# A change to a kernel

A Trainium2 kernel in raw Bass. Each change is traced through the code before it is run; then its result is given, and at the end why.

## The inputs

From the reference program:

~~~python
kernel_name = 'mk_macaron_d1_jaxref_r8_44c463'
~~~

The reference program's inputs, by name, type and shape:

~~~text
L0_attn_x: float32 [8, 256, 128]
L0_attn_w_qkv: float32 [3072, 128]
L0_attn_w_fproj: float32 [64, 32]
L0_attn_b_fproj: float32 [64]
L0_attn_w_out: float32 [128, 1024]
L0_attn_b_out: float32 [128]
L0_ffn_wg: float32 [64, 128]
L0_ffn_shared_w1: float32 [768, 128]
L0_ffn_shared_w2: float32 [128, 384]
L0_ffn_expert_w1: float32 [64, 768, 128]
L0_ffn_expert_w2: float32 [64, 128, 384]
~~~

## The kernel

This version passes the check below. Parts that the changes do not touch are left out, as marked.

~~~python
from contextlib import ExitStack
import numpy as np
import concourse.bass as bass
from concourse import mybir
F32 = mybir.dt.float32
BF16 = mybir.dt.bfloat16
I32 = mybir.dt.int32
U32 = mybir.dt.uint32
ALU = mybir.AluOpType
ACT = mybir.ActivationFunctionType
AX = mybir.AxisListType
P = 128
BATCH, SEQ, DIM = 8, 256, 128
TOKENS = BATCH * SEQ
TILES = TOKENS // P
TPB = SEQ // P
HEADS, DH, FREQS = 16, 64, 16
INNER = HEADS * DH
PAIRS = HEADS // 2
SCALE = DH ** -0.5
EXPERTS, TOPK, FFN, CAPACITY = 64, 8, 384, 160
# ... lines 22 to 26 left out
GT = GE * CAPACITY // P
GW = GE * CAPACITY
STEP_GROUPS = 2
STEP_EXPERTS = STEP_GROUPS * GE
STEPS = EXPERTS // STEP_EXPERTS
# ... lines 32 to 37 stand in the diff
EPS_F32 = float(np.finfo(np.float32).eps)
# ... lines 39 to 45 stand in the diff
        def sb(name, shape, dt=F32):
            return ctx.enter_context(nc.sbuf_tensor(f"{tag}_{name}", shape, dt))
        def sem(name):
            return ctx.enter_context(nc.semaphore(f"{tag}_{name}"))
# ... lines 50 to 56 stand in the diff
        xn_stored = sem("xn_stored")
        with ExitStack() as rctx:
            def rsb(name, shape, dt=F32):
                return rctx.enter_context(nc.sbuf_tensor(f"{tag}_{name}", shape, dt))
            def rsem(name):
                return rctx.enter_context(nc.semaphore(f"{tag}_{name}"))
            xn = rsb("xn", [P, TILES, DIM])
            xnT = rsb("xnT", [P, TOKENS])
            sq = half_shared
            st = rsb("st", [P, 4, TILES])
            pexp = rsb("pexp", [P, TILES])
# ... lines 68 to 95 left out
            dv = rsem("dv")
            sqd = rsem("sqd")
            rstd = rsem("rstd")
            exped = rsem("exped")
            tps = rsem("tps")
# ... lines 101 to 112 left out
            LOGB, RANKB, TRB, HB, OB, INVB = 0, 0, 2, 2, 6, 7
# ... lines 114 to 117 left out
            with nc.Block() as block:
                @block.sync
                def _(sp):
                    sp.dma_start(shsb[:, :], shw).then_inc(w_in, 16)
                    sp.dma_start(wgsb[:, :], wg).then_inc(w_in, 16)
                    for e in range(STEP_EXPERTS):
                        sp.dma_start(ring[:, e, :], wexp[e]).then_inc(w_landed[e], 16)
                    sp.wait_ge(dv, 6)
                    sp.dma_start(xn_dram.rearrange("(t p) d -> p t d", p=P), xn[:, :, :]).then_inc(xn_stored, 16)
                    y0 = ydram.rearrange("(c p r) d -> c p (r d)", p=P, r=TOPK)
                    for c in range(TILES):
                        sp.dma_start(y0[c], zeros[:, :]).then_inc(zeroed, 16)
                    sp.wait_ge(w_in, 32)
                @block.gpsimd
                def _(pool):
                    nc.gpsimd.memset(pexp[:, :], -0.5).then_inc(pconst, 1)
                    nc.gpsimd.memset(pre[:, :, 0:8, :], 0.0).then_inc(pconst, 1)
                    nc.gpsimd.iota(rowc[:, :, :].rearrange("p t k -> p (t k)"), [[1, TILES * TOPK]], base=0,
                                   channel_multiplier=0, allow_small_or_imprecise_dtypes=True).then_inc(pconst, 1)
                    pool.wait_ge(pconst, 1)
                    pool.wait_ge(dv, 5)
                    nc.gpsimd.tensor_tensor(st[:, 3, :], st[:, 2, :], pexp[:, :], ALU.pow).then_inc(rstd, 1)
                    for c in range(FC * BLOCKS):
                        b, f = c // FC, c % FC
                        pool.wait_ge(sh_c, c + 1)
                        nc.gpsimd.tensor_tensor(hid[:, b % 2, f, :], hid[:, b % 2, f, :], sil[:, c % 2, :],
                                                ALU.mult).then_inc(sh_a, 1)
                @block.vector
                def _(v):
                    n = [0]
                    def step(ins):
                        n[0] += 1
                        ins.then_inc(dv, 1)
                        v.wait_ge(dv, n[0])
                    def bc(ap, m):
                        return ap.unsqueeze(2).to_broadcast([P, TILES, m])
# ... lines 154 to 156 left out
                    v.wait_ge(sqd, 1)
                    step(nc.vector.tensor_reduce(st[:, 1, :], sq[:, :, :], AX.X, ALU.add))
                    step(nc.vector.tensor_scalar(st[:, 2, :], st[:, 1, :], 1.0 / DIM, EPS_LN, ALU.mult, ALU.add))
                    v.wait_ge(rstd, 1)
                    step(nc.vector.tensor_tensor(xn[:, :, :], xn[:, :, :], bc(st[:, 3, :], DIM), ALU.mult))
                    for c in range(BLOCKS):
                        v.wait_ge(tps, c + 1)
                        nc.vector.tensor_copy(xnT[:, c * BLK:(c + 1) * BLK], ps[:, TRB + c, :]).then_inc(tsb, 1)
# ... lines 165 to 172 left out
                    for t in range(TILES):
                        last = nc.vector.max(top[:, t, :], gate[:, t, :])
                    step(last)
                    for t in range(TILES):
                        last = nc.vector.max_index(topi[:, t, :], top[:, t, :], gate[:, t, :])
                    step(last)
                    step(nc.vector.tensor_copy(topf[:, :, :], topi[:, :, :]))
                    for t in range(TILES):
                        last = nc.vector.match_replace(work[:, t, :], top[:, t, :], gate[:, t, :], -1.0)
# ... lines 182 to 196 left out
                    for q in range(QUARTERS):
                        v.wait_ge(topr_in, q + 1)
                        last = nc.vector.tensor_tensor(
# ... lines 200 to 226 left out
                    with v.Fori(0, OT) as i:
                        for h in range(2):
# ... lines 229 to 235 left out
                            nc.vector.tensor_tensor(oh_m[:, h, :, :], iota_c[:, :, :], bk(lo_t[:, 1, :, :], COLS),
                                                    ALU.is_equal).then_inc(dv, 1)
                            v.wait_ge(dv, base + t + 1)
                            nc.vector.tensor_tensor(oh_c[:, h, 0:COLS, :], oh_m[:, h, :, :],
                                                    tokp1[:, :].unsqueeze(1).to_broadcast([P, COLS, TOPK]), ALU.mult)
                            nc.vector.tensor_tensor(oh_c[:, h, COLS:, :], oh_m[:, h, :, :],
                                                    bk(rowc[:, bass.ds(t, 1), :], COLS), ALU.mult).then_inc(oh, 1)
# ... lines 243 to 260 left out
                def _(pe):
                    nc.tensor.matmul(ps[:, INVB, 0:2 * COLS], zeros[:, 0:P // 2].bitcast(BF16),
                                     zeros[:, 0:COLS].bitcast(BF16), start=True, stop=True).then_inc(inv, 2)
                    pe.wait_ge(dv, 6)
                    for t in range(TILES):
                        mm = nc.tensor.transpose(ps[:, TRB + t // 4, (t % 4) * P:(t % 4 + 1) * P], xn[:, t, :],
                                                 ident[:, :])
                        if t % 4 == 3:
                            mm.then_inc(tps, 1)
# ... lines 270 to 276 left out
                    def up(c):
                        b, f, h = c // FC, c % FC, c % 2
                        if c == 0:
                            pe.wait_ge(tsb, BLOCKS)
# ... lines 281 to 322 left out
                def _(act):
                    act.wait_ge(dv, 3)
                    nc.scalar.activation(sq[:, :, :], xn[:, :, :], ACT.Square).then_inc(sqd, 1)
                    act.wait_ge(dv, 8)
                    nc.scalar.activation(gate[:, :, :], work[:, :, :], ACT.Exp).then_inc(exped, 1)
                    def repeat(q):
                        act.wait_ge(dv, 14)
                        nc.scalar.copy(
                            topr[:, :, :, :].rearrange("p t k e -> p (t k) e")[:, q * QC:(q + 1) * QC],
                            topf[:, :, :].rearrange("p t k -> p (t k)")[:, q * QC:(q + 1) * QC].unsqueeze(
                                2).to_broadcast([P, QC, EXPERTS])).then_inc(topr_in, 1)
# ... lines 334 to 337 left out
                    act.wait_ge(dv, 4)
                    for c in range(FC * BLOCKS):
# ... lines 340 to 346 left out
                        nc.scalar.copy(hid[:, b % 2, f, :], ps[:, HB + 2 * (c % 2), :]).then_inc(sh_c, 1)
# ... lines 348 to 352 left out
        with ExitStack() as ectx:
            def esb(name, shape, dt=F32):
                return ectx.enter_context(nc.sbuf_tensor(f"{tag}_{name}", shape, dt))
            def esem(name):
                return ectx.enter_context(nc.semaphore(f"{tag}_{name}"))
# ... lines 358 to 366 left out
            passed = esem("passed")
# ... lines 368 to 380 left out
            XB, HB, OB, GB = 0, 2, 6, 7
            with nc.Block() as block:
                @block.sync
                def _(sp):
                    with sp.Fori(1, STEPS) as i:
                        for e in range(STEP_EXPERTS):
                            sp.wait_ge(ob, STEP_EXPERTS * (i - 1) + e + 1)
                            sp.dma_start(ring[:, e, :], wexp[bass.ds(STEP_EXPERTS * i + e, 1), :, :].rearrange(
                                "e p c -> (e p) c")).then_inc(w_landed[e], 16)
                @block.gpsimd
                def _(pool):
                    def gather(i, g):
# ... lines 393 to 395 left out
                        nc.gpsimd.tensor_copy(tk[:, g, :], take[:, bass.ds(G * GT, GT)]).then_inc(tk_in, 1)
                        pool.wait_ge(tk_in, G + 1)
                        pool.sem_inc(passed, 1)
                        for s in range(GT):
                            nc.gpsimd.indirect_dma_start(
                                xg[:, g, s, :], None, xn_dram, bass.IndirectOffsetOnAxis(tk[:, g, s:s + 1], 0),
                                bounds_check=TOKENS - 1, oob_is_err=False).then_inc(got[g], 16)
                    def scatter(i, g):
# ... lines 404 to 406 left out
                        nc.gpsimd.tensor_copy(pt[:, g, :], put[:, bass.ds(G * GT, GT)]).then_inc(pt_in, 1)
                        pool.wait_ge(pt_in, G + 1)
                        pool.wait_ge(og_s, 2 * G + 2)
                        pool.sem_inc(passed, 1)
# ... lines 411 to 431 left out
                def _(pe):
# ... lines 433 to 472 left out
                    def step(i, first, last):
                        for e in range(STEP_EXPERTS):
                            g, r = e // GE, e % GE
                            if r == 2 and not (last and g == SG - 1):
                                turn_in(*((i, g + 1) if g < SG - 1 else (i + 1, 0)))
                            if e < STEP_EXPERTS - 1:
                                up(i, e + 1)
                            elif not last:
                                up(i + 1, 0)
                            down(i, e)
                            if r in (0, 1) and not (first and g == 0):
                                turn_out(*((i, g - 1) if g else (i - 1, SG - 1)), r)
# ... lines 485 to 494 left out
                def _(act):
# ... lines 496 to 515 left out
                    def step(i, first, last):
                        for e in range(STEP_EXPERTS):
                            g, r = e // GE, e % GE
                            if r == 2 and not (last and g == SG - 1):
                                group_in(*((i, g + 1) if g < SG - 1 else (i + 1, 0)))
                            if e < STEP_EXPERTS - 1:
                                silu(i, e + 1)
                            elif not last:
                                silu(i + 1, 0)
                            if r in (0, 1) and not (first and g == 0):
                                group_out(*((i, g - 1) if g else (i - 1, SG - 1)), r)
# ... lines 527 to 536 left out
                def _(v):
                    nc.vector.tensor_tensor(x[:, :, :], x[:, :, :], half_shared[:, :, :], ALU.add)
                    def product(i, e):
# ... lines 540 to 542 left out
                        nc.vector.tensor_tensor(hid[:, e % 2, :], sil[:, e % 2, :],
                                                ps[:, HB + 2 * (e % 2), 0:FC * CAPACITY], ALU.mult).then_inc(ac, 1)
# ... lines 545 to 551 left out
                    def step(i, first, last):
                        for e in range(STEP_EXPERTS):
                            if e < STEP_EXPERTS - 1:
                                product(i, e + 1)
                            elif not last:
                                product(i + 1, 0)
                            output(i, e)
                    product(0, 0)
                    step(0, True, False)
                    step(1, False, False)
# ... lines 562 to 606 stand in the diff
        def sb(name, shape, dt=F32):
            return ctx.enter_context(nc.sbuf_tensor(f"at_{name}", shape, dt))
        def sem(name):
            return ctx.enter_context(nc.semaphore(f"at_{name}"))
        QKW = 2 * P
        wq_sb = sb("wqkv", [P, PAIRS, 3 * P])
        wo_sb = sb("wout", [P, PAIRS, DIM])
        wf_sb = sb("wf", [2 * FREQS, QKW])
        four_sb = sb("four", [2 * FREQS, SEQ])
        bf_sb = sb("bf", [P, QKW])
        bo_sb = sb("bo", [P, DIM])
# ... lines 618 to 693 stand in the diff
        qT = sb("qT", [P, 2, SEQ])
        kT = sb("kT", [P, 2, 2, SEQ])
        nmax = sb("nmax", [P, 2, 2, TPB])
        rsum = sb("rsum", [P, 2, 2, TPB])
        rinv = sb("rinv", [P, 2, 2, TPB])
# ... lines 699 to 705 stand in the diff
        vev, tq = sem("vev"), sem("tq")
        qkev = sem("qkev")
        sc, mx, ex = sem("sc"), sem("mx"), sem("ex")
        rc, pn = sem("rc"), sem("pn")
        pt, pte = sem("pt"), sem("pte")
        pv, oev = sem("pv"), sem("oev")
        op, res, z = sem("op"), sem("res"), sem("z")
        QB, VB, TB, SB, PB, OB = 0, 1, 2, 3, 5, 7
        AHEAD = 3
        def pair(b, p, ahead):
            return (b, p + ahead) if p + ahead < PAIRS else (b + 1, p + ahead - PAIRS)
        def earlier(b, p, back):
# ... lines 718 to 737 stand in the diff
                    pool.wait_ge(fadd, u + 1)
                    nc.gpsimd.tensor_tensor(m1[:, p % 2, :], m1[:, p % 2, :],
                                            fenc[:, :, :].rearrange("p t c -> p (t c)"), ALU.add).then_inc(msum, 1)
                def batch(b, last):
# ... lines 742 to 751 stand in the diff
                batch(0, False)
                with pool.Fori(1, BATCH - 1) as b:
                    batch(b, False)
# ... lines 755 to 761 stand in the diff
                        mm = nc.tensor.matmul(ps[:, QB, t * QKW:(t + 1) * QKW], xs[:, t * P:(t + 1) * P],
# ... lines 763 to 772 stand in the diff
                    after(pe, qkev, u)
                    for half in range(2):
                        for t in range(TPB):
                            mm = nc.tensor.transpose(ps[:, TB, half * SEQ + t * P:half * SEQ + (t + 1) * P],
                                                     m1[:, p % 2, t * QKW + half * P:t * QKW + (half + 1) * P],
# ... lines 778 to 797 left out
                def values(b, p):
                    u = PAIRS * b + p
                    pe.wait_ge(vev, u + 1)
# ... lines 801 to 816 left out
                def batch(b, first, last):
                    for p in range(PAIRS):
                        scores(b, p, 0)
                        scores(b, p, 1)
                        if there(b, p, -1, first, last):
                            turn(*pair(b, p, 1))
                        if there(b, p, 1, first, last):
                            turn_p(*earlier(b, p, 1), 0)
# ... lines 825 to 832 stand in the diff
                            qkv(b + 1, p + AHEAD - PAIRS, xnext)
                        if p == 1 and not first:
                            pe.wait_ge(res, b)
                        if there(b, p, 1, first, last):
# ... lines 837 to 845 stand in the diff
                    batch(b, False, False)
                batch(BATCH - 1, False, True)
                for h in range(2):
                    turn_p(BATCH - 1, PAIRS - 1, h)
                values(BATCH - 1, PAIRS - 1)
                project(BATCH - 1)
            @block.vector
            def _(v):
                def rotate(b, p):
# ... lines 855 to 860 left out
                    nc.vector.tensor_tensor(
                        m2[:, p % 2, :].rearrange("p (h s i) -> p h s i", h=4 * TPB, s=2), q[:, :, ::-1, :],
                        sin[:, :, :].rearrange("p t (h s i) -> p (t h) s i", h=4, s=2), ALU.mult).then_inc(rope, 1)
                def maximum(b, p, h):
                    u = PAIRS * b + p
                    v.wait_ge(sc, 2 * u + h + 1)
                    nc.vector.tensor_reduce(nmax[:, p % 2, h, :], ps[:, SB + h, :].rearrange("p (t k) -> p t k", t=TPB),
                                            AX.X, ALU.max, negate=True).then_inc(mx, 1)
                def normalise(b, p, h):
                    u = PAIRS * b + p
                    v.wait_ge(ex, 2 * u + h + 1)
                    nc.vector.reciprocal(rinv[:, p % 2, h, :], rsum[:, p % 2, h, :]).then_inc(rc, 1)
                    v.wait_ge(rc, 2 * u + h + 1)
                    for t in range(TPB):
# ... lines 875 to 886 stand in the diff
                        maximum(b, p, 0)
                        maximum(b, p, 1)
                        normalise(b, p, 0)
# ... lines 890 to 901 stand in the diff
                def take_v(b, p):
                    u = PAIRS * b + p
                    act.wait_ge(vp, u + 1)
# ... lines 905 to 910 stand in the diff
                    after(act, sc, 2 * (u - 1))
                    nc.scalar.copy(qT[:, p % 2, :], ps[:, TB, 0:SEQ])
                    for h in range(2):
                        r = slice(h * DH, (h + 1) * DH)
                        mm = nc.scalar.copy(kT[r, p % 2, h, :], ps[r, TB, SEQ:])
# ... lines 916 to 925 left out
                def take_p(b, p, h):
# ... lines 927 to 929 left out
                    nc.scalar.copy(pT[:, h, :, :].rearrange("p j q -> p (j q)"), ps[:, PB + h, :]).then_inc(pte, 1)
                def take_o(b, p):
# ... lines 932 to 935 left out
                    nc.scalar.copy(oT[:, p, :], ps[:, OB, 0:SEQ]).then_inc(oev, 1)
                def batch(b, first, last):
                    for p in range(PAIRS):
                        if there(b, p, 2, first, last):
                            take_o(*earlier(b, p, 2))
                        exps(b, p, 0)
                        if there(b, p, -1, first, last):
                            take_qk(*pair(b, p, 1))
# ... lines 944 to 952 stand in the diff
                take_qk(0, 0)
                batch(0, True, False)
                with act.Fori(1, BATCH - 1) as b:
                    batch(b, False, False)
                batch(BATCH - 1, False, True)
# ... lines 958 to 961 left out
def build(nc, t, out):
    with ExitStack() as ctx:
        def sb(name, shape, dt=F32):
            return ctx.enter_context(nc.sbuf_tensor(name, shape, dt))
        ps = ctx.enter_context(nc.psum_tensor("ps", [P, 8, BLK], F32))
        x = sb("x", [P, TILES, DIM])
        ident = sb("ident", [P, P])
# ... lines 969 to 971 left out
        before = sb("before", [P, P], BF16)
# ... lines 973 to 975 left out
        xn_dram = nc.dram_tensor("xn_rows", [TOKENS, DIM], F32, kind="Internal").ap()
        y_dram = [nc.dram_tensor(f"y_rows{i}", [YROWS, DIM], F32, kind="Internal").ap() for i in range(2)]
        x_in = ctx.enter_context(nc.semaphore("x_in"))
        c0 = ctx.enter_context(nc.semaphore("c0"))
        with nc.Block() as block:
            @block.sync
            def _(sp):
                sp.dma_start(x[:, :, :], t["x"].rearrange("(t p) d -> p t d", p=P)).then_inc(x_in, 16)
                sp.wait_ge(x_in, 16)
            @block.vector
            def _(v):
                nc.vector.memset(zeros[:, :], 0.0)
                nc.vector.memset(ones_bf[:, :], 1.0)
            @block.gpsimd
            def _(pool):
                nc.gpsimd.memset(ident[:, :], 1.0).then_inc(c0, 1)
                nc.gpsimd.memset(before[:, :], 1.0).then_inc(c0, 1)
                nc.gpsimd.iota(iota_e[:, :], [[1, EXPERTS]], base=0, channel_multiplier=0,
                               allow_small_or_imprecise_dtypes=True)
                nc.gpsimd.iota(iota_p[:, :, :], [[1, P], [0, TOPK]], base=0, channel_multiplier=0,
                               allow_small_or_imprecise_dtypes=True)
                nc.gpsimd.iota(iota_c[:, :, :], [[1, COLS], [0, TOPK]], base=0, channel_multiplier=0,
                               allow_small_or_imprecise_dtypes=True)
                nc.gpsimd.iota(tokp1[:, :], [[0, TOPK]], base=1, channel_multiplier=1,
                               allow_small_or_imprecise_dtypes=True)
                pool.wait_ge(c0, 2)
                nc.gpsimd.affine_select(out=ident[:, :], in_=ident[:, :], compare_op=ALU.is_equal, fill=0.0, base=0,
                                        pattern=[[-1, P]], channel_multiplier=1)
                nc.gpsimd.affine_select(out=before[:, :], in_=before[:, :], compare_op=ALU.is_gt, fill=0.0, base=0,
# ... lines 1005 to 1014 stand in the diff
    ang = np.repeat(pos * freqs.astype(np.float32), 2, axis=1)
    sin, cos = np.sin(ang), np.cos(ang)
    sign = np.where(np.arange(DH) < DH // 2, -1.0, 1.0).astype(np.float32)
    pf = pos * np.arange(1, FREQS + 1, dtype=np.float32)
    four = np.concatenate([np.sin(pf), np.cos(pf)], axis=1).T
    def tile(a):
        a = a.reshape(TPB, P, DH).transpose(1, 0, 2).astype(np.float32)
        return np.concatenate([np.float32(SCALE) * a] * 2 + [a] * 2, axis=2)
    return tile(cos), tile(sin * sign), np.ascontiguousarray(four).astype(np.float32)
def kernel(L0_attn_x, L0_attn_w_qkv, L0_attn_w_fproj, L0_attn_b_fproj, L0_attn_w_out, L0_attn_b_out, L0_ffn_wg,
# ... lines 1025 to 1031 stand in the diff
    wqkv = np.asarray(L0_attn_w_qkv).reshape(3, PAIRS, P, DIM).transpose(3, 1, 0, 2).reshape(DIM, PAIRS, 3 * P)
    wout = np.asarray(L0_attn_w_out).T.reshape(PAIRS, P, DIM).transpose(1, 0, 2)
    wf = np.asarray(L0_attn_w_fproj).T
    bf = np.asarray(L0_attn_b_fproj)
# ... lines 1036 to 1043 stand in the diff
        "bo": np.broadcast_to(np.asarray(L0_attn_b_out), (P, DIM)),
        "cos": cos, "sin": sin, "four": four,
    }
    arrays = {n: np.ascontiguousarray(a) for n, a in arrays.items()}
    nc = bacc.Bacc("TRN2", target_bir_lowering=False, num_devices=1)
    t = {n: nc.dram_tensor(f"in_{n}", a.shape, mybir.dt.from_np(a.dtype), kind="ExternalInput").ap()
# ... lines 1050 to 1054 left out
~~~

## The check

Each version is built for the chip and then run in the instruction-level simulator with its race detector on. The run must end, and the outputs must be finite and agree with the reference within bounds. A version can fail by a data race, a semaphore race, a deadlock, NaN or inf, wrong values, a read of memory that it has not written, or a refusal by the build. The simulator fills memory that was never written with NaN and refuses most reads of bytes that still belong to an earlier tile.

## Change 1, to the kernel above

~~~diff
--- before.py
+++ after.py
@@ -32,6 +32,7 @@
 BLK = 512
 BLOCKS = TOKENS // BLK
 YROWS = TOKENS * TOPK
+YB = 2
 RANK_CAP = 240.0
 FAR = 32768.0
 EPS_LN = 1e-5
@@ -39,7 +40,7 @@
 def after(eng, sem, count):
     if not isinstance(count, int) or count > 0:
         eng.wait_ge(sem, count)
-def ffn(nc, x, consts, w, ydram, xn_dram, ps, tag, out_dram=None):
+def experts(nc, x, wk, consts, w, ydram, xn_dram, ps, tag):
     wexp, shw, wg = w
     ident, iota_e, iota_p, iota_c, before, ones_bf, tokp1, zeros = consts
     with ExitStack() as ctx:
@@ -50,7 +51,6 @@
         ring = sb("ring", [P, STEP_EXPERTS, WCOLS])
         take = sb("take", [P, COLS], I32)
         put = sb("put", [P, COLS], I32)
-        wk = sb("wk", [P, TILES, TOPK])
         w_landed = [sem(f"w_landed{i}") for i in range(STEP_EXPERTS)]
         half_shared = sb("half_shared", [P, TILES, DIM])
         zeroed = sem("zeroed")
@@ -562,45 +562,38 @@
                     with v.Fori(2, STEPS - 1) as i:
                         step(i, False, False)
                     step(STEPS - 1, False, True)
-        with ExitStack() as cctx:
-            YB = 4
-            yt = cctx.enter_context(nc.sbuf_tensor(f"{tag}_yt", [P, 2, YB, TOPK * DIM], F32))
-            y_in = [cctx.enter_context(nc.semaphore(f"{tag}_y_in{q}")) for q in range(2)]
-            summed = cctx.enter_context(nc.semaphore(f"{tag}_summed"))
-            stored = cctx.enter_context(nc.semaphore(f"{tag}_stored"))
-            ysrc = ydram.rearrange("(c p r) d -> c p (r d)", p=P, r=TOPK)
-            QS = TILES // YB
-            with nc.Block() as block:
-                @block.sync
-                def _(sp):
-                    for q in range(QS):
-                        if q >= 2:
-                            sp.wait_ge(summed, TOPK * (q - 1))
-                        sp.dma_start(yt[:, q % 2, :, :], ysrc[q * YB:(q + 1) * YB].rearrange("c p w -> p c w")
-                                     ).then_inc(y_in[q % 2], 16)
-                    if out_dram is not None:
-                        dst = out_dram.rearrange("(t p) d -> p t d", p=P)
-                        for q in range(QS):
-                            sp.wait_ge(summed, TOPK * (q + 1))
-                            sp.dma_start(dst[:, q * YB:(q + 1) * YB, :], x[:, q * YB:(q + 1) * YB, :]
-                                         ).then_inc(stored, 16)
-                        sp.wait_ge(stored, 16 * QS)
-                @block.vector
-                def _(v):
-                    n = 0
-                    for q in range(QS):
-                        v.wait_ge(y_in[q % 2], 16 * (q // 2 + 1))
-                        for k in range(TOPK):
-                            if k:
-                                v.wait_ge(summed, n)
-                            for j in range(YB):
-                                t = q * YB + j
-                                last = nc.vector.scalar_tensor_tensor(
-                                    x[:, t, :], yt[:, q % 2, j, k * DIM:(k + 1) * DIM], wk[:, t, k:k + 1],
-                                    x[:, t, :], ALU.mult, ALU.add)
-                            n += 1
-                            last.then_inc(summed, 1)
-def attention(nc, x, attn_w, consts, ps):
+def weighted_sum(nc, x, wk, ydram, out_dram):
+    with ExitStack() as ctx:
+        yt = ctx.enter_context(nc.sbuf_tensor("ws_yt", [P, TILES, TOPK * DIM], F32))
+        y_in = [ctx.enter_context(nc.semaphore(f"ws_y_in{q}")) for q in range(TILES // YB)]
+        summed = ctx.enter_context(nc.semaphore("ws_summed"))
+        stored = ctx.enter_context(nc.semaphore("ws_stored"))
+        ysrc = ydram.rearrange("(c p r) d -> p c (r d)", p=P, r=TOPK)
+        dst = out_dram.rearrange("(t p) d -> p t d", p=P)
+        with nc.Block() as block:
+            @block.sync
+            def _(sp):
+                for q in range(TILES // YB):
+                    sp.dma_start(yt[:, q * YB:(q + 1) * YB, :], ysrc[:, q * YB:(q + 1) * YB, :]).then_inc(y_in[q], 16)
+                for q in range(TILES // YB):
+                    sp.wait_ge(summed, TOPK * (q + 1))
+                    sp.dma_start(dst[:, q * YB:(q + 1) * YB, :], x[:, q * YB:(q + 1) * YB, :]).then_inc(stored, 16)
+                sp.wait_ge(stored, 16 * (TILES // YB))
+            @block.vector
+            def _(v):
+                n = 0
+                for q in range(TILES // YB):
+                    v.wait_ge(y_in[q], 16)
+                    for k in range(TOPK):
+                        if k:
+                            v.wait_ge(summed, n)
+                        for t in range(q * YB, (q + 1) * YB):
+                            last = nc.vector.scalar_tensor_tensor(
+                                x[:, t, :], yt[:, t, k * DIM:(k + 1) * DIM], wk[:, t, k:k + 1], x[:, t, :],
+                                ALU.mult, ALU.add)
+                        n += 1
+                        last.then_inc(summed, 1)
+def attention(nc, x, wk, ydram, attn_w, consts, ps):
     wqkv, wout, wf, bf, bo, tabs, four = attn_w
     ident = consts[0]
     with ExitStack() as ctx:
@@ -618,76 +611,14 @@
         cos = sb("cos", [P, TPB, QKW])
         sin = sb("sin", [P, TPB, QKW])
         fenc = sb("fenc", [P, TPB, QKW])
-        xall = sb("xall", [P, TOKENS])
         xcur = sb("xcur", [P, SEQ])
         xnext = sb("xnext", [P, SEQ])
-        loaded = sem("loaded")
-        ready = sem("ready")
-        with ExitStack() as lctx:
-            xn = lctx.enter_context(nc.sbuf_tensor("at_xn", [P, TILES, DIM], F32))
-            sq = lctx.enter_context(nc.sbuf_tensor("at_sq", [P, TILES, DIM], F32))
-            st = lctx.enter_context(nc.sbuf_tensor("at_st", [P, 4, TILES], F32))
-            pexp = lctx.enter_context(nc.sbuf_tensor("at_pexp", [P, TILES], F32))
-            dv, sqd, rstd, tps, fe = (lctx.enter_context(nc.semaphore(f"at_{q}"))
-                                      for q in ("dv", "sqd", "rstd", "tps", "fe"))
-            with nc.Block() as block:
-                @block.sync
-                def _(sp):
-                    for dst, src in ((wq_sb[:, :, :], wqkv), (wo_sb[:, :, :], wout), (wf_sb[:, :], wf),
-                                     (four_sb[:, :], four), (bf_sb[:, :], bf), (bo_sb[:, :], bo),
-                                     (cos[:, :, :], tabs[0]), (sin[:, :, :], tabs[1])):
-                        sp.dma_start(dst, src).then_inc(loaded, 16)
-                    sp.wait_ge(loaded, 128)
-                @block.gpsimd
-                def _(pool):
-                    nc.gpsimd.memset(pexp[:, :], -0.5).then_inc(ready, 1)
-                    pool.wait_ge(ready, 1)
-                    pool.wait_ge(dv, 5)
-                    nc.gpsimd.tensor_tensor(st[:, 3, :], st[:, 2, :], pexp[:, :], ALU.pow).then_inc(rstd, 1)
-                @block.vector
-                def _(v):
-                    n = [0]
-                    def step(ins):
-                        n[0] += 1
-                        ins.then_inc(dv, 1)
-                        v.wait_ge(dv, n[0])
-                    def bc(ap):
-                        return ap.unsqueeze(2).to_broadcast([P, TILES, DIM])
-                    step(nc.vector.tensor_reduce(st[:, 0, :], x[:, :, :], AX.X, ALU.add))
-                    step(nc.vector.tensor_scalar(st[:, 0, :], st[:, 0, :], 1.0 / DIM, None, ALU.mult))
-                    step(nc.vector.tensor_tensor(xn[:, :, :], x[:, :, :], bc(st[:, 0, :]), ALU.subtract))
-                    v.wait_ge(sqd, 1)
-                    step(nc.vector.tensor_reduce(st[:, 1, :], sq[:, :, :], AX.X, ALU.add))
-                    step(nc.vector.tensor_scalar(st[:, 2, :], st[:, 1, :], 1.0 / DIM, EPS_LN, ALU.mult, ALU.add))
-                    v.wait_ge(rstd, 1)
-                    step(nc.vector.tensor_tensor(xn[:, :, :], xn[:, :, :], bc(st[:, 3, :]), ALU.mult))
-                    v.wait_ge(loaded, 128)
-                    nc.vector.tensor_tensor(x[:, :, :], x[:, :, :],
-                                            bo_sb[:, :].unsqueeze(1).to_broadcast([P, TILES, DIM]), ALU.add)
-                    v.wait_ge(fe, 1)
-                    step(nc.vector.tensor_tensor(fenc[:, :, :], ps[:, 0, :].rearrange("p (t c) -> p t c", t=TPB),
-                                                 bf_sb[:, :].unsqueeze(1).to_broadcast([P, TPB, QKW]), ALU.add))
-                    step(nc.vector.tensor_scalar(fenc[:, :, 0:P], fenc[:, :, 0:P], SCALE, None, ALU.mult))
-                    for c in range(BLOCKS):
-                        v.wait_ge(tps, c + 1)
-                        nc.vector.tensor_copy(xall[:, c * BLK:(c + 1) * BLK], ps[:, 2 + c, :])
-                @block.scalar
-                def _(act):
-                    act.wait_ge(dv, 3)
-                    nc.scalar.activation(sq[:, :, :], xn[:, :, :], ACT.Square).then_inc(sqd, 1)
-                @block.tensor
-                def _(pe):
-                    pe.wait_ge(loaded, 128)
-                    for t in range(TPB):
-                        mm = nc.tensor.matmul(ps[:, 0, t * QKW:(t + 1) * QKW], four_sb[:, t * P:(t + 1) * P],
-                                              wf_sb[:, :], start=True, stop=True)
-                    mm.then_inc(fe, 1)
-                    pe.wait_ge(dv, 6)
-                    for t in range(TILES):
-                        mm = nc.tensor.transpose(ps[:, 2 + t // 4, (t % 4) * P:(t % 4 + 1) * P], xn[:, t, :],
-                                                 ident[:, :])
-                        if t % 4 == 3:
-                            mm.then_inc(tps, 1)
+        xn = sb("xn", [P, TPB, DIM])
+        yt = sb("yt", [P, TILES, TOPK * DIM])
+        bst = sb("bst", [P, TPB, 6])
+        mv = sb("mv", [P, TPB, 2])
+        st = sb("st", [P, 2, TPB])
+        pexp = sb("pexp", [P, TPB])
         m1 = sb("m1", [P, 2, TPB * QKW])
         m2 = sb("m2", [P, 2, TPB * QKW])
         vsb = sb("v", [P, PAIRS, TPB, P])
@@ -699,7 +630,11 @@
         prob = sb("prob", [P, 2, 2, TPB, SEQ])
         pT = sb("pT", [P, 2, TPB, SEQ])
         oT = sb("oTh", [P, PAIRS, SEQ])
-        passed = sem("passed")
+        passed, passed_v = sem("passed"), sem("passed_v")
+        loaded, fe, fs, const = sem("loaded"), sem("fe"), sem("fs"), sem("const")
+        y_in, summed = sem("y_in"), sem("summed")
+        bn, agg, var, rstd = sem("bn"), sem("agg"), sem("var"), sem("rstd")
+        xnd, biased, xt = sem("xnd"), sem("biased"), sem("xt")
         xc, xx = sem("xc"), sem("xx")
         qk, vp = sem("qk"), sem("vp")
         rope, fadd, msum = sem("rope"), sem("fadd"), sem("msum")
@@ -718,20 +653,34 @@
             return (b, p - back) if p >= back else (b - 1, p - back + PAIRS)
         def there(b, p, back, first, last):
             return not (first and p - back < 0) and not (last and p - back >= PAIRS)
+        LN_STATS, LN_MEAN, LN_APPLY, LN_BIAS = 0, 1, 2, 3
+        LN_TURN = 3
+        LOADS = 8
         with nc.Block() as block:
+            @block.sync
+            def _(sp):
+                ysrc = ydram.rearrange("(c p r) d -> p c (r d)", p=P, r=TOPK)
+                for b in range(BATCH):
+                    ts = slice(TPB * b, TPB * (b + 1))
+                    sp.dma_start(yt[:, ts, :], ysrc[:, ts, :]).then_inc(y_in, 16)
+                    sp.wait_ge(y_in, 16 * (b + 1))
             @block.gpsimd
             def _(pool):
+                nc.gpsimd.memset(pexp[:, :], -0.5).then_inc(const, 1)
+                pool.wait_ge(const, 1)
                 nc.gpsimd.memset(kT[:, :, :, :], 0.0).then_inc(z, 1)
                 def load_cur(b):
                     after(pool, vp, PAIRS * b)
+                    pool.wait_ge(xx, b + 1)
                     pool.sem_inc(passed, 1)
-                    nc.gpsimd.tensor_copy(xcur[:, :], xall[:, bass.ds(b * SEQ, SEQ)]).then_inc(xc, 1)
-                def load_next(b):
-                    after(pool, vp, PAIRS * (b - 1) + AHEAD)
-                    pool.sem_inc(passed, 1)
-                    nc.gpsimd.tensor_copy(xnext[:, :], xall[:, bass.ds(b * SEQ, SEQ)]).then_inc(xx, 1)
+                    nc.gpsimd.tensor_copy(xcur[:, :], xnext[:, :]).then_inc(xc, 1)
+                def root(b):
+                    pool.wait_ge(var, b + 1)
+                    nc.gpsimd.tensor_tensor(st[:, 1, :], st[:, 0, :], pexp[:, :], ALU.pow).then_inc(rstd, 1)
                 def add(b, p):
                     u = PAIRS * b + p
+                    if isinstance(u, int) and u == 0:
+                        pool.wait_ge(fs, 2)
                     pool.wait_ge(rope, u + 1)
                     nc.gpsimd.tensor_tensor(m1[:, p % 2, :], m1[:, p % 2, :], m2[:, p % 2, :],
                                             ALU.add).then_inc(fadd, 1)
@@ -742,10 +691,11 @@
                     for p in range(PAIRS):
                         if there(b, p, -2, False, last):
                             add(*pair(b, p, 2))
-                        if p == 0 and not last:
-                            load_next(b + 1)
+                        if p == LN_MEAN and not last:
+                            root(b + 1)
                         if p == PAIRS - AHEAD and not last:
                             load_cur(b + 1)
+                root(0)
                 load_cur(0)
                 add(0, 0)
                 add(0, 1)
@@ -755,7 +705,7 @@
                 batch(BATCH - 1, True)
             @block.tensor
             def _(pe):
-                def qkv(b, p, xs):
+                def qkv(b, p, xs, turned=None):
                     u = PAIRS * b + p
                     after(pe, rope, u)
                     for t in range(TPB):
@@ -763,10 +713,18 @@
                                               wq_sb[:, p, 0:QKW], start=True, stop=True)
                     mm.then_inc(qk, 1)
                     after(pe, vev, u)
+                    if p == (AHEAD + LN_TURN) % PAIRS and turned is not None:
+                        pe.wait_ge(xx, turned)
                     for t in range(TPB):
                         mm = nc.tensor.matmul(ps[:, VB, t * P:(t + 1) * P], xs[:, t * P:(t + 1) * P],
                                               wq_sb[:, p, QKW:], start=True, stop=True)
                     mm.then_inc(vp, 1)
+                def turn_x(b, v_taken):
+                    pe.wait_ge(xnd, b + 1)
+                    after(pe, vev, v_taken)
+                    for t in range(TPB):
+                        mm = nc.tensor.transpose(ps[:, VB, SEQ + t * P:SEQ + (t + 1) * P], xn[:, t, :], ident[:, :])
+                    mm.then_inc(xt, 1)
                 def turn(b, p):
                     u = PAIRS * b + p
                     pe.wait_ge(msum, u + 1)
@@ -825,8 +783,10 @@
                             turn_p(*earlier(b, p, 1), 1)
                         if p == 1 and not first:
                             project(b - 1)
+                        if p == LN_TURN and not last:
+                            turn_x(b + 1, PAIRS * b + p + AHEAD)
                         if p + AHEAD < PAIRS:
-                            qkv(b, p + AHEAD, xcur)
+                            qkv(b, p + AHEAD, xcur, None if last else b + 2)
                         elif not last:
                             if p + AHEAD == PAIRS:
                                 pe.wait_ge(xx, b + 1)
@@ -837,9 +797,17 @@
                             values(*earlier(b, p, 1))
                         if p == PAIRS - 1 and not last:
                             pe.wait_ge(xc, b + 2)
+                pe.wait_ge(loaded, 16 * LOADS)
+                for t in range(TPB):
+                    mm = nc.tensor.matmul(ps[:, QB, t * QKW:(t + 1) * QKW], four_sb[:, t * P:(t + 1) * P],
+                                          wf_sb[:, :], start=True, stop=True)
+                mm.then_inc(fe, 1)
+                turn_x(0, 0)
+                pe.wait_ge(fs, 1)
+                pe.wait_ge(xx, 1)
+                for p in range(AHEAD):
+                    qkv(0, p, xnext)
                 pe.wait_ge(xc, 1)
-                for p in range(AHEAD):
-                    qkv(0, p, xcur)
                 turn(0, 0)
                 batch(0, True, False)
                 with pe.Fori(1, BATCH - 1) as b:
@@ -875,12 +843,50 @@
                         mm = nc.vector.tensor_scalar(prob[:, p % 2, h, t, :], prob[:, p % 2, h, t, :],
                                                      rinv[:, p % 2, h, t:t + 1], None, ALU.mult)
                     mm.then_inc(pn, 1)
+                def choice(b, k):
+                    if k == 0:
+                        v.wait_ge(y_in, 16 * (b + 1))
+                    after(v, summed, TOPK * b + k)
+                    for j in range(TPB):
+                        t = bass.ds(TPB * b + j, 1)
+                        mm = nc.vector.scalar_tensor_tensor(
+                            x[:, t, :], yt[:, t, k * DIM:(k + 1) * DIM],
+                            wk[:, t, k:k + 1].rearrange("p a b -> p (a b)"), x[:, t, :], ALU.mult, ALU.add)
+                    mm.then_inc(summed, 1)
+                def stats(b):
+                    v.wait_ge(summed, TOPK * (b + 1))
+                    for j in range(TPB):
+                        mm = nc.vector.bn_stats(bst[:, j, :], x[:, bass.ds(TPB * b + j, 1), :].rearrange(
+                            "p a d -> p (a d)"))
+                    mm.then_inc(bn, 1)
+                def mean(b):
+                    v.wait_ge(bn, b + 1)
+                    v.sem_inc(passed_v, 1)
+                    for j in range(TPB):
+                        mm = nc.vector.bn_aggr(mv[:, j, :], bst[:, j, :])
+                    mm.then_inc(agg, 1)
+                    v.wait_ge(agg, b + 1)
+                    nc.vector.tensor_scalar(st[:, 0, :], mv[:, :, 1], EPS_LN, None, ALU.add).then_inc(var, 1)
+                def apply(b):
+                    v.wait_ge(rstd, b + 1)
+                    after(v, xt, b)
+                    for j in range(TPB):
+                        mm = nc.vector.tensor_scalar(
+                            xn[:, j, :], x[:, bass.ds(TPB * b + j, 1), :].rearrange("p a d -> p (a d)"),
+                            mv[:, j, 0:1], st[:, 1, j:j + 1], ALU.subtract, ALU.mult)
+                    mm.then_inc(xnd, 1)
+                def bias(b):
+                    v.wait_ge(xnd, b + 1)
+                    xs = x[:, bass.ds(TPB * b, TPB), :]
+                    nc.vector.tensor_tensor(xs, xs, bo_sb[:, :].unsqueeze(1).to_broadcast([P, TPB, DIM]),
+                                            ALU.add).then_inc(biased, 1)
                 def residual(b):
+                    v.wait_ge(biased, b + 1)
                     v.wait_ge(op, b + 1)
                     xs = x[:, bass.ds(TPB * b, TPB), :]
                     nc.vector.tensor_tensor(xs, ps[:, OB, 0:SEQ].rearrange("p (t d) -> p t d", t=TPB), xs,
                                             ALU.add).then_inc(res, 1)
-                def batch(b, first, last):
+                def batch(b, first, last, more):
                     for p in range(PAIRS):
                         if there(b, p, -2, first, last):
                             rotate(*pair(b, p, 2))
@@ -890,12 +896,41 @@
                         normalise(b, p, 1)
                         if p == 1 and not first:
                             residual(b - 1)
+                        if more:
+                            choice(b + 2, p)
+                        if not last:
+                            if p == LN_STATS:
+                                stats(b + 1)
+                            if p == LN_MEAN:
+                                mean(b + 1)
+                            if p == LN_APPLY:
+                                apply(b + 1)
+                            if p == LN_BIAS:
+                                bias(b + 1)
+                for k in range(TOPK):
+                    choice(0, k)
+                stats(0)
+                mean(0)
+                for k in range(TOPK // 2):
+                    choice(1, k)
+                apply(0)
+                v.wait_ge(loaded, 16 * LOADS)
+                bias(0)
+                v.wait_ge(fe, 1)
+                nc.vector.tensor_tensor(fenc[:, :, :], ps[:, QB, :].rearrange("p (t c) -> p t c", t=TPB),
+                                        bf_sb[:, :].unsqueeze(1).to_broadcast([P, TPB, QKW]), ALU.add
+                                        ).then_inc(fs, 1)
+                v.wait_ge(fs, 1)
+                nc.vector.tensor_scalar(fenc[:, :, 0:P], fenc[:, :, 0:P], SCALE, None, ALU.mult).then_inc(fs, 1)
+                for k in range(TOPK // 2, TOPK):
+                    choice(1, k)
                 rotate(0, 0)
                 rotate(0, 1)
-                batch(0, True, False)
-                with v.Fori(1, BATCH - 1) as b:
-                    batch(b, False, False)
-                batch(BATCH - 1, False, True)
+                batch(0, True, False, True)
+                with v.Fori(1, BATCH - 2) as b:
+                    batch(b, False, False, True)
+                batch(BATCH - 2, False, False, False)
+                batch(BATCH - 1, False, True, False)
                 residual(BATCH - 1)
             @block.scalar
             def _(act):
@@ -905,6 +940,11 @@
                     after(act, pv, 2 * (u - PAIRS + 1))
                     nc.scalar.copy(vsb[:, p, :, :].rearrange("p t d -> p (t d)"), ps[:, VB, 0:TPB * P]
                                    ).then_inc(vev, 1)
+                def take_x(b):
+                    act.wait_ge(xt, b + 1)
+                    after(act, vp, PAIRS * (b - 1) + AHEAD)
+                    after(act, xc, b)
+                    nc.scalar.copy(xnext[:, :], ps[:, VB, SEQ:]).then_inc(xx, 1)
                 def take_qk(b, p):
                     u = PAIRS * b + p
                     act.wait_ge(tq, u + 1)
@@ -944,9 +984,16 @@
                         if there(b, p, 1, first, last):
                             take_p(*earlier(b, p, 1), 0)
                             take_p(*earlier(b, p, 1), 1)
+                        if p == LN_TURN and not last:
+                            take_x(b + 1)
                         exps(b, p, 1)
                         if there(b, p, -AHEAD, first, last):
                             take_v(*pair(b, p, AHEAD))
+                for dst, src in ((wq_sb[:, :, :], wqkv), (wo_sb[:, :, :], wout), (wf_sb[:, :], wf),
+                                 (four_sb[:, :], four), (bf_sb[:, :], bf), (bo_sb[:, :], bo),
+                                 (cos[:, :, :], tabs[0]), (sin[:, :, :], tabs[1])):
+                    act.dma_start(dst, src).then_inc(loaded, 16)
+                take_x(0)
                 act.wait_ge(z, 1)
                 for p in range(AHEAD):
                     take_v(0, p)
@@ -1005,10 +1052,12 @@
                                         pattern=[[1, P]], channel_multiplier=-1)
         consts = (ident, iota_e, iota_p, iota_c, before, ones_bf, tokp1, zeros)
         fw = (t["wexp"], t["shw"], t["wg"])
-        ffn(nc, x, consts, fw, y_dram[0], xn_dram, ps, "f1")
-        attention(nc, x, (t["wqkv"], t["wout"], t["wf"], t["bf"], t["bo"], (t["cos"], t["sin"]), t["four"]),
-                  consts, ps)
-        ffn(nc, x, consts, fw, y_dram[1], xn_dram, ps, "f2", out_dram=out)
+        wk = sb("wk", [P, TILES, TOPK])
+        experts(nc, x, wk, consts, fw, y_dram[0], xn_dram, ps, "f1")
+        attention(nc, x, wk, y_dram[0],
+                  (t["wqkv"], t["wout"], t["wf"], t["bf"], t["bo"], (t["cos"], t["sin"]), t["four"]), consts, ps)
+        experts(nc, x, wk, consts, fw, y_dram[1], xn_dram, ps, "f2")
+        weighted_sum(nc, x, wk, y_dram[1], out)
 def tables():
     pos = np.arange(SEQ, dtype=np.float32)[:, None]
     freqs = np.float32(10000.0) ** (-np.arange(0, DH, 2, dtype=np.float32) / np.float32(DH))
@@ -1025,7 +1074,7 @@
            L0_ffn_shared_w1, L0_ffn_shared_w2, L0_ffn_expert_w1, L0_ffn_expert_w2):
     import concourse.bacc as bacc
     from concourse.bass_utils import run_bass_kernel_spmd
-    def experts(w1, w2):
+    def joined(w1, w2):
         a = np.asarray(w1).transpose(0, 2, 1)
         b = np.asarray(w2).transpose(0, 2, 1).reshape(-1, FC, P, DIM).transpose(0, 2, 1, 3).reshape(-1, P, FC * DIM)
         return np.ascontiguousarray(np.concatenate([a, b], axis=2))
@@ -1036,8 +1085,8 @@
     cos, sin, four = tables()
     arrays = {
         "x": np.asarray(L0_attn_x).reshape(TOKENS, DIM),
-        "wexp": experts(L0_ffn_expert_w1, L0_ffn_expert_w2),
-        "shw": experts(np.asarray(L0_ffn_shared_w1)[None], np.asarray(L0_ffn_shared_w2)[None])[0],
+        "wexp": joined(L0_ffn_expert_w1, L0_ffn_expert_w2),
+        "shw": joined(np.asarray(L0_ffn_shared_w1)[None], np.asarray(L0_ffn_shared_w2)[None])[0],
         "wg": np.asarray(L0_ffn_wg).T,
         "wqkv": wqkv, "wout": wout,
         "wf": np.concatenate([wf] * 4, axis=1), "bf": np.broadcast_to(np.concatenate([bf] * 4), (P, 4 * DH)),
~~~

### Trace

1. The diff, in order.
- `YB = 2` becomes global. `ffn` becomes `experts`, with `wk` passed in and no final sum.
- `weighted_sum` is new: `yt` [P,16,1024], eight `y_in` semaphores, `summed`, `stored`.
- In attention, `xall` and the prologue block go. `xn`, `yt`, `bst`, `mv`, `st`, `pexp` and new semaphores come.
- SP streams `yt`. Pool gets `root` and a new `load_cur`. `add` waits on `fs`.
- PE gets `turn_x` into bank VB columns 256..511, `turned` in `qkv`, and a new prelude.
- Vector gets `choice`, `stats`, `mean`, `apply`, `bias` and a new batch split. ACT gets `take_x` and the weight loads.
- `build` allocates `wk`; a host helper is renamed `joined`.

2. Space. Attention's `yt` is 16*1024*4 = 64 KiB per partition. The other printed attention buffers (weights 16, tables 6, m1/m2 8, v 8, kT 4, prob 8, pT 4, oT 8, small ones) come to roughly 75 KiB. With `x` and constants the total stays far below the usable 208 KiB. In `weighted_sum` the attention buffers are released, leaving 64 KiB plus globals.

3. Who writes `wk` and `y_dram` before attention? Both belong to the preceding `experts` blocks. The removed sum was also a separate `nc.Block` after them, so the block boundary still stands between. `wk` is rewritten only by the second `experts`, after attention's block. The scatter tail is left out, but the printed change does not touch it.

4. The `yt` stream. SP issues one DMA, `.then_inc(y_in, 16)`, then `sp.wait_ge(y_in, 16 * (b + 1))`. The Trainium skill warns that two DMAs in flight on one semaphore can satisfy a wait early; here only one is in flight. `choice(b,0)` waits for 16(b+1), so batch b has fully landed.

5. `choice` counts. `summed` reaches 8 for each batch. `choice(b,k)` waits for 8b+k, so each addition onto the same `x` row follows the previous one's completion. The prelude does batches 0 and 1; batch 0 does 2; `Fori(1, 6)` gives b = 1..5 and handles 3..7. The total is 64. `stats(7)` in batch 6 waits for 64. No row is skipped or out of range.

6. LayerNorm chain on Vector. `stats` increments `bn`, `mean` waits `bn` b+1, then `agg` b+1, then writes `st[:,0]` with `var`. Pool's `root` waits `var` and increments `rstd`; `apply` waits `rstd`. Are `bst`, `mv` and `st` overwritten while read?
- `bst`: the next `stats` follows the `agg` wait.
- `mv` and `st[:,1]`: the next `mean` follows `bias`, whose `xnd` wait covers `apply`.
- `st[:,0]`: the previous `root` is finished, as `apply` waited on it.
- `xn`: `apply(b)` waits `xt` b, so the earlier transposes are done.

7. Does `bias` alter `x` before `apply` has read it? `v.wait_ge(xnd, b + 1)` closes it. `residual(b)` waits `biased` b+1 and `op` b+1, so that read-modify-write is ordered too.

8. Bank VB. V results occupy columns 0..255 and the transposes 256..511 of the same bank. For the Trainium skill, PE writing while ACT reads one bank and quadrant is a collision even at disjoint columns. At p=3 of batch b, PE has issued V units up to 8b+5. `turn_x(b + 1, PAIRS * b + p + AHEAD)` waits `vev` 8b+6: all taken. The following `qkv(b, 6, ...)` writes only QB before its `pe.wait_ge(xx, turned)`; 6 equals (3+3)%8 and `turned` = b+2. `take_x(b+1)` raises `xx` to b+2, so ACT's read has ended before V is written again. In the last batch no `turn_x` occurs and `turned` is None.

9. The retained `pe.wait_ge(xx, b + 1)` at p=5 looks one too small, since `take_x(0)` now gives `xx` its first increment. Can PE read `xnext` too early? At p=3 PE already waited for b+2 inside `qkv(b,6)`. The p=5 wait is redundant, not harmful.

10. Overwriting `xnext`. `take_x(b+1)` waits `vp` 8b+3, so `qkv(b,0..2)` from `xnext` is complete, and `xc` b+1, so `load_cur(b)` has copied it. `load_cur(b+1)` waits `vp` 8(b+1) for `xcur` readers and `xx` b+2 for new data. PE at p=7 waits `xc` b+2 before `xcur` is used. For b=0: `vp` -5 and `xc` 0 are skipped, and `qkv(0,0..2)` reads `xnext` after `xx` 1; `xc` 1 precedes `xcur` use.

11. Prelude. ACT's eight loads total 128 on `loaded`; PE and Vector wait for the full 128. PE's Fourier product in QB increments `fe`; Vector reads it, raising `fs` to 1, and PE waits `fs` 1 before QB is rewritten. The scaling waits `fs` 1 and raises it to 2; Pool's first `add` waits 2. `cos`, `sin`, `bo_sb` and `bf_sb` are read after Vector's load wait, and PE's projection weights after PE's.

12. Deadlock in the prelude? Vector: `choice(0)`, `stats`, `mean`; Pool memsets and then `root(0)`; Vector `apply(0)`; PE `turn_x(0)`; ACT `take_x(0)`; PE `qkv(0,0)`. PE's `fe` product needs only loads, and Vector reaches its `fe` wait after `apply(0)`. `z` is incremented before Pool blocks in `root(0)`. `qkv(0,1)` waits `rope` 1, which `rotate(0,0)` supplies without needing later PE work in the printed lines. No cycle.

13. Deadlock in a middle batch? PE at p=3 needs `xnd` b+2 from Vector's p=2. That needs `rstd`, from Pool's p=1 after `add(b,3)`, fed by `rotate(b,3)` at Vector p=1. ACT's `take_x` at p=3 follows `exps`, `take_qk` and `take_p`; their PE producers precede `turn_x`. `vev` 8b+6 comes from ACT's p=2. Every edge points backwards.

14. `weighted_sum`. Each quarter-pair q has its own `y_in[q]`, waited at 16. Successive k wait `summed` n; output q waits 8(q+1), and later writes touch other rows. SP waits `stored` 128 at the end. Shapes [P,2,1024] and [P,2,128] match.

15. Operand legality. `bn_stats` on 128 fp32 elements writes 6, `bn_aggr` turns 6 into 2, and pointer scalars are [P,1], with `wk` rearranged to that. Pool touches only SBUF. A register-offset pointer scalar inside `Fori` is a small unknown: the Trainium skill does not say whether a builder limits it.

16. Weighing. No traced place fails. The riskiest access is the transposed rows sharing bank VB with V; `after(pe, vev, v_taken)` before and `pe.wait_ge(xx, turned)` after close it. The forecast is a pass, with the remaining doubt on register-offset operands and left-out lines.

Verdict before the run: it passes the check (chance of passing: 82 in 100).

### Result

The version passed the check.

## Why change 1 passed

A near version failed with a data race:

~~~text
RaceCondition: Single-core race (core 0)
READ(at_bo) without proper synchronization with prior op WRITE(at_bo) that updates at_loaded to 96, but this READ only waited on at_loaded >= 0. The prior op is SDMA packets on HWDGE queue of Activation (qActDynamicHW) engines 0,1,2,3,4,5,6,7,8,9,10,11,12,13,14,15 (#5 on engine 0).
Prior Instruction I-4594 : ACT DMACopy out=[dt.float32@at_bo_set:[[128, 128], [1, 128]]] in=[dt.float32@in_bo_set:[[128, 128], [1, 128]]] queue=qActDynamicHW mode=Copy oob_is_err=True cce_op=AluOpType.bypass single_packet=False ant_dge_precooked=True  update:S[at_loaded]+=16
[cut]
~~~

From that version to this one:

~~~diff
--- before.py
+++ after.py
@@ -915,7 +915,7 @@
                     choice(1, k)
                 apply(0)
+                v.wait_ge(loaded, 16 * LOADS)
                 bias(0)
                 v.wait_ge(fe, 1)
-                v.wait_ge(loaded, 16 * LOADS)
                 nc.vector.tensor_tensor(fenc[:, :, :], ps[:, QB, :].rearrange("p (t c) -> p t c", t=TPB),
                                         bf_sb[:, :].unsqueeze(1).to_broadcast([P, TPB, QKW]), ALU.add
~~~

The break that the near version shows is `bias(0)` reading `bo_sb` before its weights land. The old prologue block waited for `loaded` at 128 on SP, Vector and PE, and its end ordered everything after it. Now ACT issues the eight loads inside the attention block, so each engine that reads a loaded buffer needs a wait that covers that load before the read.

On Vector the first reader of a loaded buffer is `bias(0)`, and `v.wait_ge(loaded, 16 * LOADS)` stands just before it. ACT's list puts `bo_sb` sixth, so its increment brings `loaded` to 6*16 = 96, the figure in the message.

The near version placed that wait after `bias(0)` and `v.wait_ge(fe, 1)`. Its `READ(at_bo)` had waited on `at_loaded >= 0` only. The cut message does not name the reader, but `bias(0)` is the likely one: the moved wait stands ahead of every other printed reader of a loaded buffer on Vector. `bias` itself waits only on `xnd`, which follows from `x`, the sums and the statistics, not from the bias load.

The deciding rule is in the Trainium skill's DMA page: the data of a DMA has landed only once its full increment has arrived. As the loads share one semaphore, waiting for all 128 is the sound form.

On a chip. No chip run of this version is shown, and a pass in the simulator leaves that open.

The trace in hindsight. The forecast was right. Step 11 decided it: it counts eight loads to 128 and places the reads of `bo_sb` and `bf_sb` after Vector's wait; the near version broke that order for `bo_sb`. Step 16 ranked the VB bank sharing as riskiest; the near run shows the load wait matters too, while VB without its waits was not run. Steps 3, 12 and 13 lean on left-out lines (the scatter tail, `rotate`'s opening, parts of ACT's loop). The pass settles, for the build and simulator, step 15's register-offset pointer scalar and the deadlock questions.

To carry over. When a change removes a block that loaded constants and issues those loads beside the compute, find each engine's first reader of every loaded buffer and check that the full-count wait stands before it, not merely before a later reader.
